# Rework of the attention software pipeline: four-deep softmax buffer, deferred activation quantisation on GpSimd, earlier softmax reciprocal and reordered DMA queue

A Trainium2 kernel in raw Bass, reviewed for correctness before it was run.

## The reference

~~~python
import numpy as np
import jax
import jax.numpy as jnp
def _softmax(x, axis=-1):
    return jax.nn.softmax(x, axis=axis)
def _gelu(x):
    return jax.nn.gelu(x, approximate=True)
def _silu(x):
    return jax.nn.silu(x)
def _sigmoid(x):
    return jax.nn.sigmoid(x)
def _layernorm(x, axis=-1, eps=1e-05):
    m = jnp.mean(x, axis=axis, keepdims=True)
    v = jnp.var(x, axis=axis, keepdims=True)
    return (x - m) / jnp.sqrt(v + eps)
def _scatter_add(tgt, idx, src, axis=0):
    return tgt.at[idx].add(src)
def _segment_sum(src, seg, n):
    return jax.ops.segment_sum(src, seg, n)
kernel_name = 'mk_prb_d1_jaxref_r4_faa65b'
def setup_inputs(seed: int=0):
    np.random.seed(seed)
    _w = jnp.asarray
    def _L0_attn_setup():
        import jax, jax.numpy as jnp
        import numpy as np
        B, T = (4, 512)
        D_MODEL = 256
        N_HEADS = 8
        HEAD_DIM = 64
        KV_LRANK = 64
        def _orthogonalize_per_head(w):
            chunks = w.reshape(N_HEADS, HEAD_DIM, D_MODEL)
            def ns(m):
                A = m @ m.T
                Bm = 1.5 * jnp.eye(HEAD_DIM, dtype=m.dtype) - 0.5 * A
                return Bm @ m
            return jax.vmap(ns)(chunks).reshape(w.shape)
        key = jax.random.key(seed)
        ks = jax.random.split(key, 6)
        def lin(k, out_dim, in_dim):
            bound = 1.0 / np.sqrt(in_dim)
            return jax.random.uniform(k, (out_dim, in_dim), jnp.float32, -bound, bound)
        Wq = _orthogonalize_per_head(lin(ks[0], N_HEADS * HEAD_DIM, D_MODEL))
        return {'x': jax.random.normal(ks[1], (B, T, D_MODEL), jnp.float32), 'Wq': Wq, 'Wkv_down': lin(ks[2], KV_LRANK, D_MODEL), 'Wk_up': lin(ks[3], N_HEADS * HEAD_DIM, KV_LRANK), 'Wv_up': lin(ks[4], N_HEADS * HEAD_DIM, KV_LRANK), 'Wo': lin(ks[5], D_MODEL, N_HEADS * HEAD_DIM)}
    _L0_attn_in = _L0_attn_setup()
    def _L0_ffn_setup():
        import jax, jax.numpy as jnp
        import numpy as np
        BLOCK = 16
        _GRID = jnp.array([0.0, 0.5, 1.0, 1.5, 2.0, 3.0, 4.0, 6.0], dtype=jnp.float32)
        _MID = jnp.array([0.25, 0.75, 1.25, 1.75, 2.5, 3.5, 5.0], dtype=jnp.float32)
        def fp4_quant_dequant(x):
            shape = x.shape
            xb = x.reshape(shape[:-1] + (shape[-1] // BLOCK, BLOCK))
            scale = jnp.max(jnp.abs(xb), axis=-1, keepdims=True) / 6.0
            scale = jnp.maximum(scale, jnp.float32(1e-12))
            xn = xb / scale
            idx = jnp.searchsorted(_MID, jnp.abs(xn))
            q = _GRID[idx] * jnp.sign(xn) * scale
            return q.reshape(shape)
        def fp4_linear(x, w):
            xq = fp4_quant_dequant(x)
            wq = fp4_quant_dequant(w)
            return jnp.einsum('bsk,nk->bsn', xq, wq)
        key = jax.random.key(seed)
        k1, k2, k3, k4 = jax.random.split(key, 4)
        H, I = (256, 704)
        x = jax.random.normal(k1, (4, 1024, H), dtype=jnp.float32)
        w_gate = jax.random.normal(k2, (I, H), dtype=jnp.float32) * 0.02
        w_up = jax.random.normal(k3, (I, H), dtype=jnp.float32) * 0.02
        w_down = jax.random.normal(k4, (H, I), dtype=jnp.float32) * 0.02
        return {'x': x, 'w_gate': w_gate, 'w_up': w_up, 'w_down': w_down}
    _L0_ffn_in = _L0_ffn_setup()
    _d = {'L0_attn_x': _L0_attn_in['x'], 'L0_attn_Wq': _L0_attn_in['Wq'], 'L0_attn_Wkv_down': _L0_attn_in['Wkv_down'], 'L0_attn_Wk_up': _L0_attn_in['Wk_up'], 'L0_attn_Wv_up': _L0_attn_in['Wv_up'], 'L0_attn_Wo': _L0_attn_in['Wo'], 'L0_ffn_w_gate': _L0_ffn_in['w_gate'], 'L0_ffn_w_up': _L0_ffn_in['w_up'], 'L0_ffn_w_down': _L0_ffn_in['w_down']}
    _x0 = _d['L0_attn_x']
    _d['L0_attn_x'] = jax.random.normal(jax.random.fold_in(jax.random.key(seed), 1), (16, 512, 256), dtype=_x0.dtype)
    del _x0
    return _d
def reference(L0_attn_x, L0_attn_Wq, L0_attn_Wkv_down, L0_attn_Wk_up, L0_attn_Wv_up, L0_attn_Wo, L0_ffn_w_gate, L0_ffn_w_up, L0_ffn_w_down):
    def _L0_attn_ref(x, Wq, Wkv_down, Wk_up, Wv_up, Wo):
        import jax, jax.numpy as jnp
        import numpy as np
        B, T = (4, 512)
        D_MODEL = 256
        N_HEADS = 8
        HEAD_DIM = 64
        KV_LRANK = 64
        def _orthogonalize_per_head(w):
            chunks = w.reshape(N_HEADS, HEAD_DIM, D_MODEL)
            def ns(m):
                A = m @ m.T
                Bm = 1.5 * jnp.eye(HEAD_DIM, dtype=m.dtype) - 0.5 * A
                return Bm @ m
            return jax.vmap(ns)(chunks).reshape(w.shape)
        b, t, _ = x.shape
        q = (x @ Wq.T).reshape(b, t, N_HEADS, HEAD_DIM)
        kv_latent = x @ Wkv_down.T
        k = (kv_latent @ Wk_up.T).reshape(b, t, N_HEADS, HEAD_DIM)
        v = (kv_latent @ Wv_up.T).reshape(b, t, N_HEADS, HEAD_DIM)
        scale = HEAD_DIM ** (-0.5)
        scores = jnp.einsum('bqhd,bkhd->bhqk', q, k) * scale
        attn = jax.nn.softmax(scores, axis=-1)
        out = jnp.einsum('bhqk,bkhd->bqhd', attn, v)
        out = out.reshape(b, t, N_HEADS * HEAD_DIM)
        return out @ Wo.T
    def _L0_ffn_ref(x, w_gate, w_up, w_down):
        import jax, jax.numpy as jnp
        import numpy as np
        BLOCK = 16
        _GRID = jnp.array([0.0, 0.5, 1.0, 1.5, 2.0, 3.0, 4.0, 6.0], dtype=jnp.float32)
        _MID = jnp.array([0.25, 0.75, 1.25, 1.75, 2.5, 3.5, 5.0], dtype=jnp.float32)
        def fp4_quant_dequant(x):
            shape = x.shape
            xb = x.reshape(shape[:-1] + (shape[-1] // BLOCK, BLOCK))
            scale = jnp.max(jnp.abs(xb), axis=-1, keepdims=True) / 6.0
            scale = jnp.maximum(scale, jnp.float32(1e-12))
            xn = xb / scale
            idx = jnp.searchsorted(_MID, jnp.abs(xn))
            q = _GRID[idx] * jnp.sign(xn) * scale
            return q.reshape(shape)
        def fp4_linear(x, w):
            xq = fp4_quant_dequant(x)
            wq = fp4_quant_dequant(w)
            return jnp.einsum('bsk,nk->bsn', xq, wq)
        gate = fp4_linear(x, w_gate)
        y = fp4_linear(x, w_up)
        h = jax.nn.silu(gate) * y
        return fp4_linear(h, w_down)
    x = L0_attn_x
    xn = _layernorm(x, axis=-1)
    x = x + _L0_attn_ref(xn, L0_attn_Wq, L0_attn_Wkv_down, L0_attn_Wk_up, L0_attn_Wv_up, L0_attn_Wo) + _L0_ffn_ref(xn, L0_ffn_w_gate, L0_ffn_w_up, L0_ffn_w_down)
    return x
_drawn_inputs = setup_inputs
def setup_inputs(seed=0):
    import zlib
    import numpy as np
    out = dict(_drawn_inputs(seed))
    spreads = {}
    factors = {'L0_attn_Wq': 7.928,
     'L0_attn_Wkv_down': 6.075,
     'L0_attn_Wk_up': 7.83,
     'L0_attn_Wv_up': 5.112,
     'L0_attn_Wo': 5.029,
     'L0_ffn_w_gate': 8.0,
     'L0_ffn_w_up': 8.0,
     'L0_ffn_w_down': 8.0}
    for name, (base, spread) in spreads.items():
        noise = np.random.default_rng([zlib.crc32(name.encode()), seed]).standard_normal(out[name].shape)
        drawn = base * np.exp(spread * noise) if base else spread * noise
        out[name] = jnp.asarray(drawn.astype(out[name].dtype))
    for name, factor in factors.items():
        out[name] = (out[name] * factor).astype(out[name].dtype)
    return out
~~~

## The kernel before

This version passed the check below.

Parts that the change does not touch are left out, as marked.

~~~python
from contextlib import ExitStack
import concourse.bass as bass
from concourse import mybir
ALU = mybir.AluOpType
ACT = mybir.ActivationFunctionType
AX = mybir.AxisListType
F32 = mybir.dt.float32
F32R = mybir.dt.float32r
U32 = mybir.dt.uint32
P = 128
BLOCK = 16
EXPONENT = 0x7F800000
MAGIC = 1.5 * 2.0 ** 22
LEAST_SCALE = 1e-12
SHRINK = 1.0 + 2.0 ** -22
LN_EPS = 1e-5
SCALE_STEPS = 4
ROUND_STEPS = 3
class At:
    def __init__(self, c, k=0, i=None):
        self.c, self.k, self.i = c, k, i
    def plus(self, d):
        return At(self.c + d, self.k, self.i)
    def over(self, n):
        return At(self.c // n, self.k // n, self.i)
    def times(self, n, d=0):
        return At(self.c * n + d, self.k * n, self.i)
    def value(self):
        return self.c if self.i is None else self.i * self.k + self.c
    def n(self, per=1, add=0):
        return self.times(per, add).value()
    def any(self, per=1, add=0):
        return self.i is not None or self.c * per + add > 0
    def within(self, n):
        return self.i is not None or 0 <= self.c < n
def transformer_layer(nc, x, Wq, Wkv_down, Wk_up, Wv_up, Wo, w_gate, w_up, w_down, out):
    B, T, D = x.shape
    R = Wkv_down.shape[0]
    HD = Wq.shape[0]
    DH = 64
    H = HD // DH
    I = w_gate.shape[0]
    PAIRS = H // 2
    QH = 4
    CH = T // P
    KD = D // P
    HALF = I // 2
    IB = [(a, min(P, HALF - a)) for a in range(0, HALF, P)]
    NB = len(IB)
    SLOTS = B * H
    assert R == DH == 64 and H == 2 * CH and T == 512 and KD == 2 and HALF % BLOCK == 0 and NB == 3
    assert B % 2 == 0 and B >= 6
    with ExitStack() as ctx:
        def sb(name, shape, dt=F32):
            return ctx.enter_context(nc.sbuf_tensor(name, shape, dt))
        def sem(name):
            return ctx.enter_context(nc.semaphore(name))
        x_in = sb("x_in", [P, 2, CH, D])
        acc = sb("acc", [P, 2, CH, D])
        xn = sb("xn", [P, 2, D])
        xq = sb("xq", [P, 2, D])
        xt_hi = sb("xt_hi", [P, 2, 2 * KD, T], F32R)
        xt_lo = sb("xt_lo", [P, 2, 2 * KD, T], F32R)
        lat = sb("lat", [P, 2, T], F32R)
        lat1 = sb("lat1", [R + 1, 2, T], F32R)
        lat_tok = sb("lat_tok", [P, 2, CH, P], F32R)
        lat_tok_lo = sb("lat_tok_lo", [P, 2, CH, R], F32R)
        q_hi = sb("q_hi", [P, QH, T], F32R)
        q_lo = sb("q_lo", [R + 1, QH, T], F32R)
        with nc.sbuf_tensor("weights_in", [P, (2 * CH + 2) * T], F32) as stage:
            pflat = stage[:, :]
        probs = sb("probs", [P, 2, T])
        probs_hi = sb("probs_hi", [P, CH, T], F32R)
        probs_lo = sb("probs_lo", [P, CH, T], F32R)
        raw = sb("raw", [P, 2, T])
        inv_b = sb("inv_b", [R, 2, T])
        on = sb("on", [P, T])
        on_hi = sb("on_hi", [P, PAIRS, T], F32R)
        on_lo = sb("on_lo", [P, PAIRS, T], F32R)
        hid = sb("hid", [P, 2, HALF])
        hq = sb("hq", [P, 2, NB * P])
        ht_hi = sb("ht_hi", [P, 2, NB, P], F32R)
        ht_lo = sb("ht_lo", [P, 2, NB, P], F32R)
        h_norm = sb("h_norm", [P, HALF])
        x_norm = sb("x_norm", [P, D])
        NBH, NBX = HALF // BLOCK, D // BLOCK
        h_small = sb("h_small", [P, 2, 4, NBH])
        x_small = sb("x_small", [P, 2, 4, NBX])
        wgu_hi = sb("wgu_hi", [P, KD, 2 * I], F32R)
        wgu_lo = sb("wgu_lo", [P, KD, 2 * I], F32R)
# ... lines 91 to 100 left out
        neg_max = sb("neg_max", [CH, 2, P], F32R)
        den = sb("den", [32, 2, T // 32])
        inv_den = sb("inv_den", [32, 2, T // 32])
        stats = sb("stats", [P, 2, 6])
        mean_var = sb("mean_var", [P, 2, 2])
        rstd = sb("rstd", [P, 2, 2])
        minus_half = sb("minus_half", [P, 1])
        inv_rows = nc.dram_tensor("inv_rows", (2, T), F32).ap()
        aflat = acc[:, :, :, :].rearrange("p a b c -> p (a b c)")
        NR = -(-I // P)
# ... lines 111 to 123 left out
        def psum(name):
            return ctx.enter_context(nc.psum_tensor(name, [P, 512], F32))
# ... lines 126 to 177 left out
        inv_stored = sem("inv_stored")
        inv_spread = sem("inv_spread")
        on_done = sem("on_done")
        on_hi_done = sem("on_hi_done")
        on_lo_done = sem("on_lo_done")
# ... lines 183 to 188 left out
        h_norm_done = sem("h_norm_done")
        h_round = sem("h_round")
        h_grid = sem("h_grid")
        hq_done = sem("hq_done")
        ht_psum = sem("ht_psum")
        ht_hi_done = sem("ht_hi_done")
        ht_lo_done = sem("ht_lo_done")
# ... lines 196 to 200 left out
        def next_chunk(t):
            s = t.over(H)
            n = s.plus(1).times(CH, t.c % H)
            return n if t.c % H < CH and n.within(B * CH) else None
        def norm_chunk(t):
            return next_chunk(t.plus(1))
        def q_pair(t):
            m = t.plus(3).over(2)
            return m if t.c % 2 and m.within(B * PAIRS) else None
        def lat_seq(t):
            s = t.over(H).plus(1)
            return s if t.c % H == 4 and s.within(B) else None
        def ltok_seq(t):
            s = t.over(H).plus(1)
            return s if t.c % H == 5 and s.within(B) else None
        def wov_half(t):
            s = t.over(H).plus(-1)
            m = s.times(2, t.c % H - 3)
            return m if t.c % H in (3, 4) and m.within(B * 2) else None
        def gu_slot(t):
            return t if t.within(SLOTS) else None
        def last_m0(t):
            return wov_half(t.plus(-1))
        LEAD = [At(c) for c in range(-H - 1, 0)]
        TAIL = [At(SLOTS + c) for c in range(5)]
        def lead_slots(slot):
            for t in LEAD:
                slot(t)
        def all_slots(eng, slot):
            for c in range(2 * H):
                slot(At(c))
            with eng.Fori(1, B // 2 - 1) as i:
                for c in range(2 * H):
                    slot(At(c, 2 * H, i))
            for c in range(SLOTS - 2 * H, SLOTS):
                slot(At(c))
            for t in TAIL:
                slot(t)
        def early_jobs():
# ... lines 240 to 248 left out
        def late_jobs():
# ... lines 250 to 255 left out
            for j in range(2):
                for n, (a, w) in enumerate(IB):
                    yield ("down", (j * HALF + a, w), w, D, wd_hi[0:w, j, n, :], wd_lo[0:w, j, n, :], 0.5)
        spare = aflat[:, (NR + 1) * D:(NR + 1) * D + 8 * NBH].rearrange("p (r k b) -> p r k b", r=2, k=4)
        w_small = [h_small[:, 0, :, :], h_small[:, 1, :, :], spare[:, 0, :, :], spare[:, 1, :, :]]
        def w_set(n):
            return h_norm if n % 2 == 0 else on
        EARLY = list(early_jobs())
        JOBS = EARLY + list(late_jobs())
        WBANKS = [st[0], st[1], po, m0]
        LOWS = [sum(job[5] is not None for job in JOBS[:n]) for n in range(len(JOBS) + 1)]
# ... lines 267 to 273 left out
        WQUANT = []
        for w in (gate_w, up_w):
            WQUANT += [(w[:, n, :], min(P, I - n * P), D) for n in range(NR)]
        for n in range(KD):
            WQUANT += [(down_w[:, n, j * HALF:(j + 1) * HALF], P, HALF) for j in range(2)]
        block = ctx.enter_context(nc.Block())
        @block.sync
        def _(sp):
            def load_x(s, c):
                if s.i is None and s.c == 1 and c == 0:
                    sp.wait_ge(w_psum, len(EARLY))
                if s.i is None and s.c >= 2:
                    sp.wait_ge(down_taken, s.plus(-2).n(H, 2 * c + 1))
                sp.dma_start(x_in[:, s.c % 2, c, :], x[s.value(), c * P:(c + 1) * P, :]).then_inc(x_loaded[s.c % 2][c], 16)
            load_x(At(0), 0)
            full = (I // P) * P
            for n, (dst, src) in enumerate(((gate_w, w_gate), (up_w, w_up))):
                sp.dma_start(dst[:, 0:I // P, :], src[0:full, :].rearrange("(n p) d -> p n d", p=P)).then_inc(f_loaded[n], 16)
                sp.dma_start(dst[0:I - full, I // P, :], src[full:I, :]).then_inc(f_loaded[n], 16)
            for c in range(1, CH):
                load_x(At(0), c)
            sp.dma_start(wq_w, Wq.rearrange("(n p) d -> p n d", p=P)).then_inc(w_loaded, 16)
            sp.dma_start(wo_w, Wo.rearrange("(n p) e -> p n e", p=P)).then_inc(w_loaded, 16)
            for u in range(2):
                sp.dma_start(latw[u * R:(u + 1) * R, :], Wkv_down).then_inc(w_loaded, 16)
            sp.wait_ge(zeroed, 1)
            for u in range(2):
                for dst, src in ((wk_bd, Wk_up), (wv_bd, Wv_up)):
                    sp.dma_start(dst[u * DH:(u + 1) * DH, :, u * R:(u + 1) * R],
                                 src.rearrange("(n u p) r -> u p n r", u=2, p=DH)[u]).then_inc(w_loaded, 16)
            sp.dma_start(down_w, w_down.rearrange("(n p) i -> p n i", p=P)).then_inc(f_loaded[2], 16)
            def slot(t):
                u = t.plus(1)
                if u.within(SLOTS):
                    sp.wait_ge(neg_done, u.n(1, 1))
                    sp.dma_start(q_lo[R:R + 1, u.c % QH, :].bitcast(F32), neg_max[:, u.c % 2, :].bitcast(F32)).then_inc(neg_placed[u.c % 2], 16)
                u = t.plus(-3)
                if u.within(SLOTS):
                    sp.wait_ge(inv_stored, u.n(16, 16))
                    sp.dma_start(inv_b[:, u.c % 2, :], inv_rows[u.c % 2:u.c % 2 + 1, :].broadcast_to([R, T])).then_inc(inv_spread, 16)
                u = t.plus(-2)
                if u.within(SLOTS):
                    sp.wait_ge(raw_done, u.n(1, 1))
                    sp.dma_start(den[:, u.c % 2, :], raw[R:R + 1, u.c % 2, :]).then_inc(den_moved, 16)
                    sp.wait_ge(inv_done, u.n(1, 1))
                    sp.dma_start(inv_rows[u.c % 2].rearrange("(p j) -> p j", p=32), inv_den[:, u.c % 2, :]).then_inc(inv_stored, 16)
                m = wov_half(t)
                if m is not None:
                    s, j = m.over(2), m.c % 2
                    if t.i is None:
                        sp.wait_ge(out_done, m.n(1, 1))
                    sp.dma_start(out[s.value(), j * 2 * P:(j + 1) * 2 * P, :].rearrange("(c p) d -> p c d", p=P),
                                 acc[:, s.c % 2, 2 * j:2 * j + 2, :]).then_inc(out_stored[s.c % 2][j], 16)
                s = t.plus(-2).over(H).plus(2)
                if t.c % 2 == 0 and s.plus(-1).within(B - 1):
                    load_x(s, (t.c - 2) % H // 2)
            lead_slots(slot)
            all_slots(sp, slot)
            for b in range(2):
                for j in range(2):
                    sp.wait_ge(out_stored[b][j], 16 * B // 2)
        @block.gpsimd
        def _(pool):
            pool.memset(pflat[:, NR * D + KD * I:NR * D + KD * I + 2 * PAIRS * P], 0.0).then_inc(zeroed, 1)
            pool.memset(ident[:, :], 0.0).then_inc(const_ready, 1)
            pool.memset(minus_half[:, :], -0.5).then_inc(const_ready, 1)
            pool.wait_ge(const_ready, 2)
            pool.affine_select(out=ident[:, :], in_=ident[:, :], compare_op=ALU.not_equal, fill=1.0,
                               base=0, pattern=[[-1, P]], channel_multiplier=1).then_inc(const_ready, 1)
            def blocks(ap):
                return ap.rearrange("p (b e) -> p b e", e=BLOCK)
            def times_blocks(dst, src, per_block):
                rows, cols = src.shape
                return pool.tensor_tensor(blocks(dst), blocks(src),
                                          per_block.unsqueeze(2).broadcast_to([rows, cols // BLOCK, BLOCK]), ALU.mult)
            def weight_norm(q):
                w, rows, cols = WQUANT[q]
                if q >= 2:
                    pool.wait_ge(wq_done, q - 1)
                pool.wait_ge(w_scales, SCALE_STEPS * (q + 1))
                times_blocks(w_set(q)[0:rows, 0:cols], w[0:rows, :], w_small[q % 4][0:rows, 3, 0:cols // BLOCK]).then_inc(w_norm_done, 1)
            def weights(t, half):
                for q in lead_work(t)[0][half:half + 1]:
# ... lines 357 to 359 left out
                    if q + 1 < len(WQUANT):
                        weight_norm(q + 1)
                    ratio = w_set(q)[0:rows, 0:cols]
                    pool.wait_ge(w_round, ROUND_STEPS * (q + 1))
                    pool.tensor_tensor(ratio, ratio, hid[0:rows, q % 2, 0:cols], ALU.subtract).then_inc(w_grid, 1)
                    pool.wait_ge(w_grid, q + 1)
                    times_blocks(w[0:rows, :], ratio, w_small[q % 4][0:rows, 1, 0:cols // BLOCK]).then_inc(wq_done, 1)
            def probs_low(t, kc):
                if t.within(SLOTS):
                    pool.wait_ge(exp_done, t.n(CH, kc + 1))
                    if t.any(CH, kc + 1 - CH):
                        pool.wait_ge(pv_done, t.n(CH, kc + 1 - CH))
                    pool.tensor_tensor(probs_lo[:, kc, :], probs[:, kc % 2, :], probs_hi[:, kc, :].bitcast(F32),
                                       ALU.subtract).then_inc(p_lo_pool, 1)
            def slot(t):
                u = t.plus(-3)
                if u.within(SLOTS):
                    v, m = u.c % 2, u.over(2)
                    pool.wait_ge(inv_spread, u.n(16, 16))
                    if m.any():
                        pool.wait_ge(on_hi_done, m.n())
                    if m.any():
                        pool.wait_ge(on_lo_done, m.n())
                    if v and t.within(SLOTS):
                        pool.wait_ge(hq_done, t.n())
                        pool.wait_ge(p_lo_pool, t.n(CH - 1))
                    elif v:
                        pool.wait_ge(hq_done, SLOTS)
                        pool.wait_ge(p_lo_pool, SLOTS * (CH - 1))
                    if v and norm_chunk(t.plus(-1)) is not None:
                        pool.wait_ge(xq_done, norm_chunk(t.plus(-1)).n(1, 1))
                    pool.tensor_tensor(on[v * R:(v + 1) * R, :], raw[0:R, v, :], inv_b[:, v, :], ALU.mult).then_inc(on_done, 1)
                    if v:
                        pool.wait_ge(on_done, u.n(1, 1))
                n = norm_chunk(t)
                if n is not None:
                    pool.wait_ge(stats_step, n.n(4, 4))
                    pool.tensor_tensor(rstd[:, n.c % 2, 1:2], rstd[:, n.c % 2, 0:1], minus_half[:, :],
                                       ALU.pow).then_inc(rstd_step, 1)
                if t.i is None and t.c < 0:
                    weights(t, 0)
                probs_low(t, 0)
                if t.within(SLOTS):
                    if t.any():
                        pool.wait_ge(hq_done, t.n())
                    pool.wait_ge(h_scales, t.n(SCALE_STEPS, SCALE_STEPS))
                    times_blocks(h_norm[:, :], hid[:, t.c % 2, :], h_small[:, t.c % 2, 3, :]).then_inc(h_norm_done, 1)
                probs_low(t, 1)
                if n is not None:
                    if n.any():
                        pool.wait_ge(xq_done, n.n())
                    pool.wait_ge(x_scales, n.n(SCALE_STEPS, SCALE_STEPS))
                    times_blocks(x_norm[:, :], xn[:, n.c % 2, :], x_small[:, n.c % 2, 3, :]).then_inc(x_norm_done, 1)
                if t.i is None and t.c < 0:
                    weights(t, 1)
                if t.within(SLOTS):
                    pool.wait_ge(h_round, t.n(ROUND_STEPS, ROUND_STEPS))
                    if t.any(1, -1):
                        pool.wait_ge(ht_psum, t.n(1, -1))
                    pool.tensor_tensor(h_norm[:, :], h_norm[:, :], hid[:, t.c % 2, :], ALU.subtract).then_inc(h_grid, 1)
                    pool.wait_ge(h_grid, t.n(1, 1))
                    times_blocks(hq[:, t.c % 2, 0:HALF], h_norm[:, :], h_small[:, t.c % 2, 1, :]).then_inc(hq_done, 1)
                probs_low(t, 2)
                if u.within(SLOTS) and u.c % 2:
                    m = u.over(2)
                    pool.wait_ge(on_hi_done, m.n(1, 1))
                    if m.over(PAIRS).any(2):
                        pool.wait_ge(wov_psum, m.over(PAIRS).n(2))
                    pool.tensor_tensor(on_lo[:, m.c % PAIRS, :], on[:, :], on_hi[:, m.c % PAIRS, :].bitcast(F32),
                                       ALU.subtract).then_inc(on_lo_done, 1)
                if n is not None:
                    pool.wait_ge(x_round, n.n(ROUND_STEPS, ROUND_STEPS))
                    if n.any(1, -1):
                        pool.wait_ge(xt_psum, n.n(1, -1))
                    pool.tensor_tensor(x_norm[:, :], x_norm[:, :], xq[:, n.c % 2, :], ALU.subtract).then_inc(x_grid, 1)
                    pool.wait_ge(x_grid, n.n(1, 1))
                    times_blocks(xq[:, n.c % 2, :], x_norm[:, :], x_small[:, n.c % 2, 1, :]).then_inc(xq_done, 1)
            lead_slots(slot)
            all_slots(pool, slot)
        @block.scalar
        def _(act):
            def jobs(numbers):
                for n in numbers:
                    _, _, rows, cols, hi, _, factor = JOBS[n]
                    act.wait_ge(w_psum, n + 1)
                    act.activation(hi, WBANKS[n % 4][0:rows, 0:cols], ACT.Copy, scale=factor).then_inc(w_hi_done, 1)
            def slot(t):
                def exp(kc):
                    if t.within(SLOTS):
                        act.wait_ge(st_psum, t.n(CH, kc + 1))
                        if t.any(CH, kc + 1 - CH):
                            act.wait_ge(pv_done, t.n(CH, kc + 1 - CH))
                        act.activation(probs_hi[:, kc, :], st[kc % 2][:, :], ACT.Exp).then_inc(exp_hi_done, 1)
                        if kc == 1 and t.any():
                            act.wait_ge(p_lo_dve, t.n())
                        elif kc != 1 and t.any(CH - 1, kc // 2 + kc // 3):
                            act.wait_ge(p_lo_pool, t.n(CH - 1, kc // 2 + kc // 3))
                        act.activation(probs[:, kc % 2, :], st[kc % 2][:, :], ACT.Exp).then_inc(exp_done, 1)
                if t.within(SLOTS):
                    act.wait_ge(gate_psum, t.n(1, 1))
                    if t.any(1, -1):
                        act.wait_ge(h_grid, t.n(1, -1))
                    act.activation(hid[:, t.c % 2, :], m0[:, 0:HALF], ACT.Tanh, scale=0.5).then_inc(tanh_done, 1)
                u = t.plus(1)
                if u.within(SLOTS):
                    act.wait_ge(mt_psum, u.n(1, 1))
                    if u.over(2).any(16):
                        act.wait_ge(neg_placed[u.c % 2], u.over(2).n(16))
                    act.activation(neg_max[:, u.c % 2, :], m2[0:CH, 0:P], ACT.Copy, scale=-1.0).then_inc(neg_done, 1)
                u = t.plus(-2)
                if u.within(SLOTS):
                    act.wait_ge(ht_psum, u.n(1, 1))
                    act.activation(ht_hi[:, u.c % 2, :, :], m2[:, 0:NB * P].rearrange("p (k q) -> p k q", k=NB),
                                   ACT.Copy).then_inc(ht_hi_done, 1)
# ... lines 474 to 476 left out
                if u.within(SLOTS):
                    act.wait_ge(pv_done, u.n(CH, CH))
                    if u.any(1, -1):
                        act.wait_ge(on_done, u.n(1, -1))
                    act.activation(raw[:, u.c % 2, :], po[:, :], ACT.Copy).then_inc(raw_done, 1)
                exp(2)
                exp(3)
# ... lines 484 to 489 left out
                if m is not None:
                    act.wait_ge(q_psum, m.n(1, 1))
                    if m.any(2 * CH, -2 * CH):
                        act.wait_ge(st_psum, m.n(2 * CH, -2 * CH))
                    for u in range(2):
# ... lines 495 to 498 left out
                if n is not None:
                    c, b = n.c % CH, n.over(CH).c % 2
                    act.wait_ge(xt_psum, n.n(1, 1))
                    act.activation(xt_hi[:, b, :, c * P:(c + 1) * P], m2[:, :].rearrange("p (k q) -> p k q", k=2 * KD),
                                   ACT.Copy).then_inc(xt_hi_done, 1)
# ... lines 504 to 509 left out
                if u.within(SLOTS) and u.c % 2:
                    m = u.over(2)
                    act.wait_ge(on_done, u.n(1, 1))
                    if m.over(PAIRS).any(2):
                        act.wait_ge(wov_psum, m.over(PAIRS).n(2))
# ... lines 515 to 520 left out
        def _(dve):
            def scales(src, small, step, done):
# ... lines 523 to 529 left out
                dve.wait_ge(step, done.n(SCALE_STEPS, 2))
                dve.reciprocal(small[:, 3, :], small[:, 2, :]).then_inc(step, 1)
            def to_grid(a, e, step, done):
                dve.tensor_scalar(e.bitcast(U32), a.bitcast(U32), EXPONENT, None, ALU.bitwise_and).then_inc(step, 1)
                dve.wait_ge(step, done.n(ROUND_STEPS, 1))
                dve.tensor_scalar(e, e, 1.0, MAGIC, ALU.max, ALU.mult).then_inc(step, 1)
                dve.wait_ge(step, done.n(ROUND_STEPS, 2))
                dve.tensor_tensor(a, a, e, ALU.add).then_inc(step, 1)
            def jobs(numbers):
                for n in numbers:
                    _, _, rows, cols, hi, lo, factor = JOBS[n]
                    if lo is not None:
                        dve.wait_ge(w_hi_done, n + 1)
                        dve.scalar_tensor_tensor(lo, WBANKS[n % 4][0:rows, 0:cols], factor, hi.bitcast(F32),
                                                 ALU.mult, ALU.subtract).then_inc(w_lo_done, 1)
            def max_rows(t, qc):
                u = t.plus(2)
# ... lines 547 to 549 left out
            def weight_scales(q):
# ... lines 551 to 553 left out
                if q >= 4:
                    dve.wait_ge(wq_done, q - 3)
                scales(w[0:rows, :], w_small[q % 4][0:rows, :, 0:cols // BLOCK], w_scales, At(q))
            def weights(t, half):
                for q in lead_work(t)[0][half:half + 1]:
# ... lines 559 to 562 left out
                    if q >= 2:
                        dve.wait_ge(w_grid, q - 1)
                    to_grid(w_set(q)[0:rows, 0:cols], hid[0:rows, q % 2, 0:cols], w_round, At(q))
            def slot(t):
                n = norm_chunk(t)
                if n is not None:
                    s, c, b = n.over(CH), n.c % CH, n.c % 2
# ... lines 570 to 576 left out
                    dve.tensor_tensor(rstd[:, b, 0:1], mean_var[:, b, 1:2], rstd[:, b, 0:1], ALU.add).then_inc(stats_step, 1)
                if t.i is None and t.c < 0:
                    weights(t, 0)
                if t.within(SLOTS):
                    h = hid[:, t.c % 2, :]
                    dve.wait_ge(tanh_done, t.n(1, 1))
                    dve.scalar_tensor_tensor(h, h, 1.0, m0[:, 0:HALF], ALU.add, ALU.mult).then_inc(silu_done, 1)
                    dve.wait_ge(up_psum, t.n(1, 1))
                    dve.wait_ge(silu_done, t.n(1, 1))
                    dve.tensor_tensor(h, h, m1[:, 0:HALF], ALU.mult).then_inc(hid_done, 1)
                max_rows(t, 0)
                max_rows(t, 1)
                u = t.plus(-2)
                if u.within(SLOTS):
                    dve.wait_ge(ht_hi_done, u.n(1, 1))
                    dve.tensor_tensor(ht_lo[:, u.c % 2, :, :], m2[:, 0:NB * P].rearrange("p (k q) -> p k q", k=NB),
                                      ht_hi[:, u.c % 2, :, :].bitcast(F32), ALU.subtract).then_inc(ht_lo_done, 1)
                if t.within(SLOTS):
                    dve.wait_ge(hid_done, t.n(1, 1))
                    if t.any(1, -1):
                        dve.wait_ge(hq_done, t.n(1, -1))
                    scales(h, h_small[:, t.c % 2, :, :], h_scales, t)
                max_rows(t, 2)
                max_rows(t, 3)
                if u.within(SLOTS):
                    s, c, j = u.over(H), u.c % H // 2, u.c % 2
                    a = acc[:, s.c % 2, c, :]
                    dve.wait_ge(down_psum, u.n(1, 1))
                    if j:
                        dve.wait_ge(down_taken, u.n())
                        before = a
                    else:
                        if s.over(2).any(16):
                            dve.wait_ge(out_stored[s.c % 2][c // 2], s.over(2).n(16))
                        before = x_in[:, s.c % 2, c, :]
                    dve.tensor_tensor(a, m0[:, 0:D], before, ALU.add).then_inc(down_taken, 1)
                if n is not None:
                    dve.wait_ge(rstd_step, n.n(1, 1))
                    if n.any(1, -1):
                        dve.wait_ge(xt_psum, n.n(1, -1))
                    dve.tensor_scalar(xn[:, b, :], chunk, mean_var[:, b, 0:1], rstd[:, b, 1:2],
                                      ALU.subtract, ALU.mult).then_inc(xn_done, 1)
                    dve.wait_ge(xn_done, n.n(1, 1))
                    if n.any(1, -1):
                        dve.wait_ge(xq_done, n.n(1, -1))
                    scales(xn[:, b, :], x_small[:, b, :, :], x_scales, n)
                if t.within(SLOTS):
                    dve.wait_ge(h_norm_done, t.n(1, 1))
                    to_grid(h_norm[:, :], hid[:, t.c % 2, :], h_round, t)
                s = lat_seq(t)
                if s is not None:
                    dve.wait_ge(lat_hi_done, s.n(2, 1))
                    low = lat[R:P, s.c % 2, :]
                    dve.tensor_tensor(low, m1[R:P, :], low.bitcast(F32), ALU.subtract).then_inc(lat_lo_done, 1)
                m = q_pair(t)
                if m is not None:
                    for v in range(2):
                        h = 2 * m.c % QH + v
                        dve.wait_ge(q_hi_done, m.n(4, 2 * v + 2))
                        dve.tensor_tensor(q_lo[0:R, h, :], m1[v * R:(v + 1) * R, :], q_hi[v * R:(v + 1) * R, h, :].bitcast(F32),
                                          ALU.subtract).then_inc(q_lo_done, 1)
                if t.i is None and t.c < 0:
                    weights(t, 1)
                m = wov_half(t)
                if m is not None:
                    s, j = m.over(2), m.c % 2
# ... lines 643 to 645 left out
                    dve.tensor_tensor(a, m0[:, :], a, ALU.add).then_inc(out_done, 1)
                m = next_chunk(t)
                if m is not None:
                    c, v = m.c % CH, m.over(CH).c % 2
                    dve.wait_ge(xt_hi_done, m.n(1, 1))
                    dve.tensor_tensor(xt_lo[:, v, :, c * P:(c + 1) * P], m2[:, :].rearrange("p (k q) -> p k q", k=2 * KD),
                                      xt_hi[:, v, :, c * P:(c + 1) * P].bitcast(F32), ALU.subtract).then_inc(xt_lo_done, 1)
                s = ltok_seq(t)
                if s is not None:
                    dve.wait_ge(ltok_part, s.n(1, 1))
                    dve.tensor_copy(lat_tok_lo[:, s.c % 2, :, :],
                                    m2[:, :].rearrange("p (c r) -> p c r", c=CH)[:, :, R:P]).then_inc(ltok_done, 1)
                u = t.plus(-2)
                if u.within(SLOTS):
                    dve.wait_ge(den_moved, u.n(16, 16))
                    if u.any(16, -16):
                        dve.wait_ge(inv_stored, u.n(16, -16))
                    dve.reciprocal(inv_den[:, u.c % 2, :], den[:, u.c % 2, :]).then_inc(inv_done, 1)
                if t.within(SLOTS):
                    kc = CH - 1
                    dve.wait_ge(exp_done, t.n(CH, CH))
                    dve.tensor_tensor(probs_lo[:, kc, :], probs[:, kc % 2, :], probs_hi[:, kc, :].bitcast(F32),
                                      ALU.subtract).then_inc(p_lo_dve, 1)
                if n is not None:
                    dve.wait_ge(x_norm_done, n.n(1, 1))
                    to_grid(x_norm[:, :], xq[:, n.c % 2, :], x_round, n)
            dve.memset(lat1[R:R + 1, :, :].bitcast(F32), 1.0).then_inc(ones_ready, 1)
            dve.memset(hq[:, :, HALF:NB * P], 0.0).then_inc(ones_ready, 1)
            dve.memset(lat_tok[:, :, :, R:P].bitcast(F32), 1.0).then_inc(ones_ready, 1)
            dve.memset(wd_hi[:, :, NB - 1, :].bitcast(F32), 0.0).then_inc(ones_ready, 1)
            dve.memset(wd_lo[:, :, NB - 1, :].bitcast(F32), 0.0).then_inc(ones_ready, 1)
            for t in LEAD:
                js = lead_work(t)[1]
                jobs(js)
# ... lines 680 to 682 left out
        def _(pe):
# ... lines 684 to 688 left out
            QUANTS = {}
            for n, job in enumerate(JOBS):
                if job[0] == "gu":
                    w, _, a, rows = job[1]
                    QUANTS[n] = (NR if w is up_w else 0) + a + -(-rows // P)
                elif job[0] == "down":
                    QUANTS[n] = len(WQUANT)
            def jobs(numbers):
                for n in numbers:
# ... lines 698 to 707 left out
                    if kind == "gu":
                        w, k, a, rows = index
                        for r in range(0, rows, P):
                            m = min(P, rows - r)
                            last = pe.transpose(bank[:, r:r + m], w[0:m, a + r // P, k * P:(k + 1) * P], ident[0:m, 0:m])
                    elif kind == "down":
                        a, w = index
                        for k in range(KD):
# ... lines 716 to 767 left out
            def turn_hidden(t):
                u = t.plus(-2)
                if u.within(SLOTS):
                    if t.plus(1).within(SLOTS):
                        pe.wait_ge(neg_done, t.n(1, 2))
                    else:
                        m2_free(t.plus(-1))
                    pe.wait_ge(hq_done, u.n(1, 1))
                    for k in range(NB):
                        last = pe.transpose(m2[:, k * P:(k + 1) * P], hq[:, u.c % 2, k * P:(k + 1) * P], ident[:, :])
                    last.then_inc(ht_psum, 1)
            def key_scores(t, kc):
                if t.within(SLOTS):
# ... lines 781 to 784 left out
                    if t.any(CH, kc - 1):
                        pe.wait_ge(exp_done, t.n(CH, kc - 1))
                    keys = slice(kc * P, (kc + 1) * P)
                    pe.matmul(st[kc % 2][:, :], lat[:, s.c % 2, keys], q_hi[:, h, :], start=True, stop=False)
                    pe.matmul(st[kc % 2][:, :], lat1[:, s.c % 2, keys], q_lo[:, h, :], start=False, stop=True).then_inc(st_psum, 1)
            def weigh(t, n):
                u, kc = (t.plus(-1), n + 2) if n < 2 else (t, n - 2)
                if u.within(SLOTS):
                    s = u.over(H)
                    if kc == 0:
                        if u.any():
                            pe.wait_ge(raw_done, u.n())
                        pe.wait_ge(ltok_done, s.n(1, 1))
                    pe.wait_ge(exp_done, u.n(CH, kc + 1))
                    pe.matmul(po[:, :], lat_tok[:, s.c % 2, kc, :], probs_hi[:, kc, :], start=(kc == 0), stop=False)
                    pe.matmul(po[0:R, :], lat_tok_lo[:, s.c % 2, kc, :], probs_hi[:, kc, :], start=False, stop=False)
                    if kc < CH - 1:
                        pe.wait_ge(p_lo_pool, u.n(CH - 1, kc + 1))
                    else:
                        pe.wait_ge(p_lo_dve, u.n(1, 1))
                    pe.matmul(po[:, :], lat_tok[:, s.c % 2, kc, :], probs_lo[:, kc, :],
                              start=False, stop=(kc == CH - 1)).then_inc(pv_done, 1)
            def slot(t):
                if t.within(SLOTS):
                    s, c, j = t.over(H), t.c % H // 2, t.c % 2
                    b, tok = s.c % 2, slice(c * P, (c + 1) * P)
                    if wov_half(t.plus(-1)) is not None:
                        pe.wait_ge(out_done, wov_half(t.plus(-1)).n(1, 1))
                    if t.any(1, -2):
                        pe.wait_ge(down_taken, t.n(1, -2))
# ... lines 815 to 892 left out
                if n is not None:
                    pe.wait_ge(xn_done, n.n(1, 1))
                    pe.wait_ge(xq_done, n.n(1, 1))
                    for v, src in enumerate((xn, xq)):
                        for k in range(KD):
                            last = pe.transpose(m2[:, (v * KD + k) * P:(v * KD + k + 1) * P],
                                                src[:, n.c % 2, k * P:(k + 1) * P], ident[:, :])
                    last.then_inc(xt_psum, 1)
                if s is not None:
                    pe.wait_ge(lat_lo_done, s.n(1, 1))
# ... lines 903 to 915 left out
_INS = ['L0_attn_x', 'L0_attn_Wq', 'L0_attn_Wkv_down', 'L0_attn_Wk_up', 'L0_attn_Wv_up', 'L0_attn_Wo',
        'L0_ffn_w_gate', 'L0_ffn_w_up', 'L0_ffn_w_down']
def kernel(**inputs):
# ... lines 919 to 924 left out
    for name in _INS:
        a = _np.ascontiguousarray(inputs[name])
        arrays[f"in_{name}_dram"] = a
        args.append(nc.dram_tensor(f"in_{name}_dram", a.shape, _mybir.dt.from_np(a.dtype), kind="ExternalInput").ap())
    shape = inputs['L0_attn_x'].shape
    out = nc.dram_tensor("out_dram", shape, _mybir.dt.float32, kind="ExternalOutput").ap()
# ... lines 931 to 933 left out
~~~

## The change

The change lets ScalarE run its exponentials further ahead by giving `probs` one buffer per key chunk instead of two shared ones. GpSimd's last quantisation steps for `hq` and `xq` move to the start of the next slot, so the pool no longer waits on VectorE at the end of a slot. The denominator chain (move, reciprocal, store, broadcast) now finishes within one slot. Output stores and input loads therefore shift by one slot, and the tail grows to six slots.

~~~diff
--- before.py
+++ after.py
@@ -66,11 +66,11 @@
         lat_tok = sb("lat_tok", [P, 2, CH, P], F32R)
         lat_tok_lo = sb("lat_tok_lo", [P, 2, CH, R], F32R)
         q_hi = sb("q_hi", [P, QH, T], F32R)
         q_lo = sb("q_lo", [R + 1, QH, T], F32R)
-        with nc.sbuf_tensor("weights_in", [P, (2 * CH + 2) * T], F32) as stage:
+        with nc.sbuf_tensor("weights_in", [P, 3 * CH * T], F32) as stage:
             pflat = stage[:, :]
-        probs = sb("probs", [P, 2, T])
+        probs = sb("probs", [P, CH, T])
         probs_hi = sb("probs_hi", [P, CH, T], F32R)
         probs_lo = sb("probs_lo", [P, CH, T], F32R)
         raw = sb("raw", [P, 2, T])
         inv_b = sb("inv_b", [R, 2, T])
@@ -221,9 +221,9 @@
             return t if t.within(SLOTS) else None
         def last_m0(t):
             return wov_half(t.plus(-1))
         LEAD = [At(c) for c in range(-H - 1, 0)]
-        TAIL = [At(SLOTS + c) for c in range(5)]
+        TAIL = [At(SLOTS + c) for c in range(6)]
         def lead_slots(slot):
             for t in LEAD:
                 slot(t)
         def all_slots(eng, slot):
@@ -302,32 +302,33 @@
                     sp.dma_start(dst[u * DH:(u + 1) * DH, :, u * R:(u + 1) * R],
                                  src.rearrange("(n u p) r -> u p n r", u=2, p=DH)[u]).then_inc(w_loaded, 16)
             sp.dma_start(down_w, w_down.rearrange("(n p) i -> p n i", p=P)).then_inc(f_loaded[2], 16)
             def slot(t):
+                u = t.plus(-2)
+                if u.within(SLOTS):
+                    sp.wait_ge(raw_done, u.n(1, 1))
+                    sp.dma_start(den[:, u.c % 2, :], raw[R:R + 1, u.c % 2, :]).then_inc(den_moved, 16)
                 u = t.plus(1)
                 if u.within(SLOTS):
                     sp.wait_ge(neg_done, u.n(1, 1))
                     sp.dma_start(q_lo[R:R + 1, u.c % QH, :].bitcast(F32), neg_max[:, u.c % 2, :].bitcast(F32)).then_inc(neg_placed[u.c % 2], 16)
-                u = t.plus(-3)
-                if u.within(SLOTS):
-                    sp.wait_ge(inv_stored, u.n(16, 16))
-                    sp.dma_start(inv_b[:, u.c % 2, :], inv_rows[u.c % 2:u.c % 2 + 1, :].broadcast_to([R, T])).then_inc(inv_spread, 16)
                 u = t.plus(-2)
                 if u.within(SLOTS):
-                    sp.wait_ge(raw_done, u.n(1, 1))
-                    sp.dma_start(den[:, u.c % 2, :], raw[R:R + 1, u.c % 2, :]).then_inc(den_moved, 16)
                     sp.wait_ge(inv_done, u.n(1, 1))
                     sp.dma_start(inv_rows[u.c % 2].rearrange("(p j) -> p j", p=32), inv_den[:, u.c % 2, :]).then_inc(inv_stored, 16)
-                m = wov_half(t)
+                m = wov_half(t.plus(-1))
                 if m is not None:
                     s, j = m.over(2), m.c % 2
                     if t.i is None:
                         sp.wait_ge(out_done, m.n(1, 1))
                     sp.dma_start(out[s.value(), j * 2 * P:(j + 1) * 2 * P, :].rearrange("(c p) d -> p c d", p=P),
                                  acc[:, s.c % 2, 2 * j:2 * j + 2, :]).then_inc(out_stored[s.c % 2][j], 16)
-                s = t.plus(-2).over(H).plus(2)
-                if t.c % 2 == 0 and s.plus(-1).within(B - 1):
-                    load_x(s, (t.c - 2) % H // 2)
+                s = t.plus(-3).over(H).plus(2)
+                if t.c % 2 and s.plus(-1).within(B - 1):
+                    load_x(s, (t.c - 3) % H // 2)
+                if u.within(SLOTS):
+                    sp.wait_ge(inv_stored, u.n(16, 16))
+                    sp.dma_start(inv_b[:, u.c % 2, :], inv_rows[u.c % 2:u.c % 2 + 1, :].broadcast_to([R, T])).then_inc(inv_spread, 16)
             lead_slots(slot)
             all_slots(sp, slot)
             for b in range(2):
                 for j in range(2):
@@ -368,9 +369,9 @@
                 if t.within(SLOTS):
                     pool.wait_ge(exp_done, t.n(CH, kc + 1))
                     if t.any(CH, kc + 1 - CH):
                         pool.wait_ge(pv_done, t.n(CH, kc + 1 - CH))
-                    pool.tensor_tensor(probs_lo[:, kc, :], probs[:, kc % 2, :], probs_hi[:, kc, :].bitcast(F32),
+                    pool.tensor_tensor(probs_lo[:, kc, :], probs[:, kc, :], probs_hi[:, kc, :].bitcast(F32),
                                        ALU.subtract).then_inc(p_lo_pool, 1)
             def slot(t):
                 u = t.plus(-3)
                 if u.within(SLOTS):
@@ -380,18 +381,33 @@
                         pool.wait_ge(on_hi_done, m.n())
                     if m.any():
                         pool.wait_ge(on_lo_done, m.n())
                     if v and t.within(SLOTS):
-                        pool.wait_ge(hq_done, t.n())
                         pool.wait_ge(p_lo_pool, t.n(CH - 1))
                     elif v:
-                        pool.wait_ge(hq_done, SLOTS)
                         pool.wait_ge(p_lo_pool, SLOTS * (CH - 1))
-                    if v and norm_chunk(t.plus(-1)) is not None:
-                        pool.wait_ge(xq_done, norm_chunk(t.plus(-1)).n(1, 1))
+                        if t.c > SLOTS:
+                            pool.wait_ge(hq_done, SLOTS)
+                            pool.wait_ge(on_done, u.n())
                     pool.tensor_tensor(on[v * R:(v + 1) * R, :], raw[0:R, v, :], inv_b[:, v, :], ALU.mult).then_inc(on_done, 1)
                     if v:
                         pool.wait_ge(on_done, u.n(1, 1))
+                w = t.plus(-1)
+                if w.within(SLOTS):
+                    pool.wait_ge(h_round, w.n(ROUND_STEPS, ROUND_STEPS))
+                    if w.any(1, -1):
+                        pool.wait_ge(ht_psum, w.n(1, -1))
+                    pool.tensor_tensor(h_norm[:, :], h_norm[:, :], hid[:, w.c % 2, :], ALU.subtract).then_inc(h_grid, 1)
+                    pool.wait_ge(h_grid, w.n(1, 1))
+                    times_blocks(hq[:, w.c % 2, 0:HALF], h_norm[:, :], h_small[:, w.c % 2, 1, :]).then_inc(hq_done, 1)
+                n = norm_chunk(w)
+                if n is not None:
+                    pool.wait_ge(x_round, n.n(ROUND_STEPS, ROUND_STEPS))
+                    if n.any(1, -1):
+                        pool.wait_ge(xt_psum, n.n(1, -1))
+                    pool.tensor_tensor(x_norm[:, :], x_norm[:, :], xq[:, n.c % 2, :], ALU.subtract).then_inc(x_grid, 1)
+                    pool.wait_ge(x_grid, n.n(1, 1))
+                    times_blocks(xq[:, n.c % 2, :], x_norm[:, :], x_small[:, n.c % 2, 1, :]).then_inc(xq_done, 1)
                 n = norm_chunk(t)
                 if n is not None:
                     pool.wait_ge(stats_step, n.n(4, 4))
                     pool.tensor_tensor(rstd[:, n.c % 2, 1:2], rstd[:, n.c % 2, 0:1], minus_half[:, :],
@@ -411,30 +427,16 @@
                     pool.wait_ge(x_scales, n.n(SCALE_STEPS, SCALE_STEPS))
                     times_blocks(x_norm[:, :], xn[:, n.c % 2, :], x_small[:, n.c % 2, 3, :]).then_inc(x_norm_done, 1)
                 if t.i is None and t.c < 0:
                     weights(t, 1)
-                if t.within(SLOTS):
-                    pool.wait_ge(h_round, t.n(ROUND_STEPS, ROUND_STEPS))
-                    if t.any(1, -1):
-                        pool.wait_ge(ht_psum, t.n(1, -1))
-                    pool.tensor_tensor(h_norm[:, :], h_norm[:, :], hid[:, t.c % 2, :], ALU.subtract).then_inc(h_grid, 1)
-                    pool.wait_ge(h_grid, t.n(1, 1))
-                    times_blocks(hq[:, t.c % 2, 0:HALF], h_norm[:, :], h_small[:, t.c % 2, 1, :]).then_inc(hq_done, 1)
                 probs_low(t, 2)
                 if u.within(SLOTS) and u.c % 2:
                     m = u.over(2)
                     pool.wait_ge(on_hi_done, m.n(1, 1))
                     if m.over(PAIRS).any(2):
                         pool.wait_ge(wov_psum, m.over(PAIRS).n(2))
                     pool.tensor_tensor(on_lo[:, m.c % PAIRS, :], on[:, :], on_hi[:, m.c % PAIRS, :].bitcast(F32),
                                        ALU.subtract).then_inc(on_lo_done, 1)
-                if n is not None:
-                    pool.wait_ge(x_round, n.n(ROUND_STEPS, ROUND_STEPS))
-                    if n.any(1, -1):
-                        pool.wait_ge(xt_psum, n.n(1, -1))
-                    pool.tensor_tensor(x_norm[:, :], x_norm[:, :], xq[:, n.c % 2, :], ALU.subtract).then_inc(x_grid, 1)
-                    pool.wait_ge(x_grid, n.n(1, 1))
-                    times_blocks(xq[:, n.c % 2, :], x_norm[:, :], x_small[:, n.c % 2, 1, :]).then_inc(xq_done, 1)
             lead_slots(slot)
             all_slots(pool, slot)
         @block.scalar
         def _(act):
@@ -449,13 +451,13 @@
                         act.wait_ge(st_psum, t.n(CH, kc + 1))
                         if t.any(CH, kc + 1 - CH):
                             act.wait_ge(pv_done, t.n(CH, kc + 1 - CH))
                         act.activation(probs_hi[:, kc, :], st[kc % 2][:, :], ACT.Exp).then_inc(exp_hi_done, 1)
-                        if kc == 1 and t.any():
+                        if kc == CH - 1 and t.any():
                             act.wait_ge(p_lo_dve, t.n())
-                        elif kc != 1 and t.any(CH - 1, kc // 2 + kc // 3):
-                            act.wait_ge(p_lo_pool, t.n(CH - 1, kc // 2 + kc // 3))
-                        act.activation(probs[:, kc % 2, :], st[kc % 2][:, :], ACT.Exp).then_inc(exp_done, 1)
+                        elif kc < CH - 1 and t.any(CH - 1, kc + 2 - CH):
+                            act.wait_ge(p_lo_pool, t.n(CH - 1, kc + 2 - CH))
+                        act.activation(probs[:, kc, :], st[kc % 2][:, :], ACT.Exp).then_inc(exp_done, 1)
                 if t.within(SLOTS):
                     act.wait_ge(gate_psum, t.n(1, 1))
                     if t.any(1, -1):
                         act.wait_ge(h_grid, t.n(1, -1))
@@ -590,8 +592,13 @@
                 if u.within(SLOTS):
                     dve.wait_ge(ht_hi_done, u.n(1, 1))
                     dve.tensor_tensor(ht_lo[:, u.c % 2, :, :], m2[:, 0:NB * P].rearrange("p (k q) -> p k q", k=NB),
                                       ht_hi[:, u.c % 2, :, :].bitcast(F32), ALU.subtract).then_inc(ht_lo_done, 1)
+                if u.within(SLOTS):
+                    dve.wait_ge(den_moved, u.n(16, 16))
+                    if u.any(16, -16):
+                        dve.wait_ge(inv_stored, u.n(16, -16))
+                    dve.reciprocal(inv_den[:, u.c % 2, :], den[:, u.c % 2, :]).then_inc(inv_done, 1)
                 if t.within(SLOTS):
                     dve.wait_ge(hid_done, t.n(1, 1))
                     if t.any(1, -1):
                         dve.wait_ge(hq_done, t.n(1, -1))
@@ -654,18 +661,12 @@
                 if s is not None:
                     dve.wait_ge(ltok_part, s.n(1, 1))
                     dve.tensor_copy(lat_tok_lo[:, s.c % 2, :, :],
                                     m2[:, :].rearrange("p (c r) -> p c r", c=CH)[:, :, R:P]).then_inc(ltok_done, 1)
-                u = t.plus(-2)
-                if u.within(SLOTS):
-                    dve.wait_ge(den_moved, u.n(16, 16))
-                    if u.any(16, -16):
-                        dve.wait_ge(inv_stored, u.n(16, -16))
-                    dve.reciprocal(inv_den[:, u.c % 2, :], den[:, u.c % 2, :]).then_inc(inv_done, 1)
                 if t.within(SLOTS):
                     kc = CH - 1
                     dve.wait_ge(exp_done, t.n(CH, CH))
-                    dve.tensor_tensor(probs_lo[:, kc, :], probs[:, kc % 2, :], probs_hi[:, kc, :].bitcast(F32),
+                    dve.tensor_tensor(probs_lo[:, kc, :], probs[:, kc, :], probs_hi[:, kc, :].bitcast(F32),
                                       ALU.subtract).then_inc(p_lo_dve, 1)
                 if n is not None:
                     dve.wait_ge(x_norm_done, n.n(1, 1))
                     to_grid(x_norm[:, :], xq[:, n.c % 2, :], x_round, n)
~~~

## The check

The check is the build for the chip, then a run in the instruction-level simulator with its race detector on. The run must end, and the outputs must be finite and agree with the reference within bounds. The ways it can end:

A. it passes
B. a data race: two accesses to the same memory (SBUF, PSUM or DRAM) that nothing orders, a PSUM bank conflict among them
C. a semaphore race: a wait that different increments can meet, or an increment or clear that is not ordered with a wait and can change what the wait sees
D. deadlock or hang: instructions wait on each other for ever, whether the build finds the cycle, the simulator stops, or the run times out
E. NaN or inf turns up in an output or on the way
F. wrong values: finite, but they differ from the reference by more than the check allows
G. a read of memory that was never written or still holds another tile's data, or an access out of bounds
H. the build refuses the kernel: no space, an operand or instruction that the hardware rules do not allow, or a check of the builder such as low-precision accumulation
I. the chip stops the program with an error

## The review, before the run

Sizes: H=8, CH=4, B=16, SLOTS=128. The lead is slots -9..-1, the loop covers 16..111, and the tail is now 128..133.

**`probs`.** ScalarE writes `probs[:, kc, :]`. GpSimd reads chunks 0..2 and VectorE reads chunk 3.
- For kc<3 the wait is `p_lo_pool >= 3t+kc-2`. That is 3(t-1)+1, +2 and +3, exactly the read of the same chunk one slot earlier.
- For kc=3 the wait is `p_lo_dve >= t`, also exact.
- `probs_hi` and `probs_lo` still rest on `pv_done`.

**Staging alias.** `weights_in` grows to 3·CH·T = 6144 words, equal to the three 2048-word tensors placed over it. First writes to them follow `st_psum`, after the lead jobs on TensorE.

**SBUF space.** The change adds 4 KiB per partition. Visible tensors plus plausible hidden weights come to about 206,000 bytes, against about 212,992 usable. It should fit, but lines 91 to 100 are not shown.

**Deferred `hq`.** `hq(t-1)` now runs in pool slot t.
- It needs `h_round` from VectorE slot t-1, and `ht_psum >= t-2`, from TensorE slot t-1.
- `tanh(t)` needs `h_grid >= t-1`, met in pool slot t-1.
- `scales` needs `hq_done >= t-1`, met in the same place.
- `turn_hidden(t)` needs `hq(t-2)`, from pool slot t-1.
- `h_norm` is rewritten only after `hq_done >= t`.

No cycle appears.

**Deferred `xq`.** `norm_chunk(t-1)` equals `next_chunk(t)`, so the TensorE transposes of slot t find `xq` early in pool slot t. It needs `x_round` from the end of VectorE slot t-1. That still follows `xt_lo` of the previous chunk, so `m2` keeps its order. Chunk 0 is normalised at slot -9 and quantised at -8, so no lead chunk is lost.

**Reciprocal chain.** SP slot t moves `den` after `raw_done`, from ScalarE slot t-1. VectorE then takes the reciprocal; SP stores it, waits on `inv_stored` and broadcasts.
- `den` reuse is ordered by `inv_done` two slots back.
- `inv_den` reuse is ordered by `inv_stored >= 16(u-1)`.
- `inv_b` and `inv_rows` reuse is ordered by `raw(u)`, which waits for `on_done >= u-1` and so for the broadcast of u-2.

**Waits left out inside the loop.** The output store and `load_x` skip `out_done` and `down_taken` when `t.i` is set, and lean on `inv_done`. The reciprocal now precedes `down_taken` and `out_done` in its slot. The shifts to `wov_half(t.plus(-1))` and `t.plus(-3)` compensate: both VectorE instructions belong to slot t-1, before the reciprocal of slot t.

**Loads.** Chunk 3 is loaded at relative slot 9 and normalised at slot 10, so it arrives in time. Sequence 1 loads at -5, -3, -1 and 1, and is needed at -1, 0, 1 and 2.

**Tail.** The last two stores fall in slots 132 and 133, and six tail slots cover them. Each `out_stored` reaches 8·16 = 128. In slot 133 the visible job selectors yield no new work.

**Pool fence before the partition-shifting `on`.** Its input is at partitions 0..63 and its output at 64..127. Up to t=128 the `hq_done` and `xq_done` waits are gone, but `p_lo_pool >= 3t` names the last pool instruction of the preceding odd slot. At t=130 the last one is `on(126)`, fenced by `on_done >= 127`. The wait after `on` is kept.

**Least trusted place.** `inv_spread` is one semaphore for consecutive broadcasts. SP slot v+2 issues broadcast v knowing that v-2 was consumed, with no wait on `inv_spread` for v-1. The DMA page of the Trainium skill warns that two DMAs sharing a semaphore can satisfy a wait early. Before the change, `h_norm_done` ordered the steady state. The old tail already had this looseness: from the visible code, no wait on `inv_spread` orders broadcast 125 before 126, or 126 before 127. That version passed, so the detector evidently accepts these broadcasts as issued.

Numerics and PSUM bank use are unchanged.

Chances: A 75%, B 6%, C 8%, D 4%, E 1%, F 1%, G 1%, H 3%, I 1%.

Forecast: A

## The result

The version passed the check.

## Which parts matter

Each of these was run through the same check:

- the change without its part at lines 306 to 320 (from `u = t.plus(1)`) of the kernel before: failed with a data race ("RaceCondition: Single-core race (core 0) / WRITE(inv_b) without proper synchronization with prior op READ(inv_b) which is Pool instruction #104, but this WRITE is only synchronized with Pool instructions through #101. The current op is SDMA packets on HWDGE queue of SP (qSPDynamicHW) engines 0,1,2,3,4,5,6,7,8,9,10,11,12,13,14,15 (#29 on engine 0). / Prior Instruction I-974 :  PL TensorTensor wait:S[inv_spread]>=16 out=[dt.float32@on_set:[[512, 64], [1, 512]]] in=[dt.float32@raw_set:[[1024, 64], [1, 512]], dt.float32@inv_b_set:[[1024, 64], [1, 512]]] op=A")
- the change without its part at lines 394 to 421 (from `n = norm_chunk(t)`) of the kernel before: deadlocked ("DeadlockException: Deadlock detected! / simulate(): machine quiescent with 33 timeline(s) still parked — deadlock: /   core 0 I-2302: parked on SemWait { wait: SyncWait { sync_type: semaphore, id: 131, ant_name: Some("xt_psum"), wait_mode: sem_ge_imm, wait_value: Some(1), wait_reg: None }, receive_overhead_ns: 8 }")
- the change without its part at lines 430 to 457 (from `if n is not None:`) of the kernel before: failed with a data race ("RaceCondition: Single-core race (core 0) / READ(xq) without proper synchronization with prior op WRITE(xq) which is Pool instruction #20, but this READ is only synchronized with Pool instructions through #19. / Prior Instruction I-675 :  PL TensorTensor wait:S[x_grid]>=1 out=[dt.float32@xq_set:[[512, 128], [1, 256]]] in=[dt.float32@x_norm_set:[[256, 128], [1, 256]], dt.float32@x_small_set+16:[[128, 128], [1, 16], [0, 16]]] op=AluOpType.mult  update:S[xq_done]++1")

## Why

The change moves work between slots and keeps one increment for each wait value. Three runs with a part left out decide part of this. The rest is counted from the lines.

**The pool's finishing blocks.** The new block at `w = t.plus(-1)` finishes `hq` for slot t-1 and `xq` for `norm_chunk(w)`. The old blocks are deleted.
- One run left out lines 394 to 421. That drops the new block and keeps the old `hq` tail, while the old `xq` tail at lines 430 to 436 stays deleted. Nothing then increments `xq_done`. In code order TensorE waits on `xq_done`, turns the chunk, and raises `xt_psum`; ScalarE then waits on `xt_psum`. The parked wait, `xt_psum` at 1, fits ScalarE's `act.wait_ge(xt_psum, n.n(1, 1))` for chunk 0. The message names no engine.
- The run without lines 430 to 457 keeps both `xq` tails, so chunk 0 is finished in slot -9 and again in slot -8, raising `xq_done` twice. It ended in a race on `xq`. The message does not name the reader or say which of the two writes it met. This run also kept the old `probs` writes on ScalarE, but it stopped before it could report on them.

With the move whole, `norm_chunk(t-1)` equals `next_chunk(t)`. TensorE's transposes in slot t then wait for a count raised early in pool slot t. For `hid`, `act.wait_ge(h_grid, t.n(1, -1))` covers the pool's subtract for t-2, its last read of that buffer, which pool slot t-1 now runs.

**`inv_b`.** Broadcast v overwrites what `on(v-2)` read. SP waits for `raw_done` at v+1 in the same slot, and that copy waited for `on_done` at v-1, which includes `on(v-2)`. Leaving out lines 306 to 320 restored the old broadcast, while the new one, inserted by line 329, stayed. Row 0 was then sent in slot 2 and again in slot 3. The second write met the pool's read that waits for `inv_spread` at 16. So the detector does watch this reuse, and the single broadcast satisfies it.

**`probs`.** ScalarE waits for `t.n(CH - 1, kc + 2 - CH)`, that is 3(t-1)+kc+1, the read of the same chunk one slot earlier. Chunk 3 waits for `p_lo_dve` at t. ScalarE's `pv_done` wait before the `probs_hi` write already implies both counts, since TensorE's `weigh` waits for the same ones before it raises `pv_done`.

**Waits skipped in the loop.** In the hardware loop SP skips `out_done` and `down_taken`, and leans on `inv_done`. The reciprocal now precedes both in VectorE's slot. `wov_half(t.plus(-1))` and `t.plus(-3)` put the stores and loads one slot later, so the needed VectorE work is in slot t-1. With `wov_half(t)` kept, the store would lose its order (not run on its own; the run without lines 306 to 320 kept it but stopped earlier).

**Tail.** The last store falls in slot 133, which `range(6)` reaches, so each `out_stored` ends at 128. With five tail slots SP's final wait would never be met (not run).

**Not settled.** No run isolates the larger `probs`, the wider staging tensor, the earlier reciprocal or the removed `hq_done` and `xq_done` fences before `on`. The pass shows only that they are accepted together. In the code shown, no wait on `inv_spread` makes SP hold broadcast v until v-1 has landed; the check did not object.

## On a chip

The Trainium skill's DMA page says two DMAs in flight on one semaphore can let a wait pass before the earlier one has fully landed. By the code, SP can issue broadcast v without waiting for `inv_spread` of v-1, so `on(v-1)` has no guarantee there from that semaphore alone. SP does wait for a full store of `inv_rows` between the two broadcasts, and by the same page an engine's semaphore write lands only after that engine's earlier writes, which may order them. Whether this ever shows on a chip was not run.

## The review in hindsight

The forecast was right. What decided it was counting both sides of each move: "`norm_chunk(t-1)` equals `next_chunk(t)`, so the TensorE transposes of slot t find `xq` early in pool slot t", and the point that the shifted store and load compensate for the earlier reciprocal. The first is what the runs without lines 394 to 421 and 430 to 457 break, by giving `xq_done` no producer or a double one.

The `inv_b` chain, "`raw(u)`, which waits for `on_done >= u-1`", is the order that a second broadcast of the same row lacked.

The least trusted place, `inv_spread`, did not fail. The review found that, from the visible code, the old tail already issued broadcasts with no wait on `inv_spread` between neighbours and had passed, and drew from it that the check accepts this. The result agrees, without proving it safe on a chip.

## What to carry to other kernels

When a block moves to another pipeline slot, confirm that it is removed from the old place and present at the new one. In the runs here a missing copy ended in a deadlock and a doubled copy in a race; by reading, the doubled copy's count no longer meant one finished item. Check too that every buffer a moved DMA overwrites is still ordered after its last reader, since sending the same row once more was enough to fail.
